# A change to a kernel

A Trainium2 kernel in raw Bass. Each change is traced through the code before it is run; then its result is given, and at the end why.

## The inputs

From the reference program:

~~~python
kernel_name = 'mk_conv_attn_hybrid_d2_conv_nchw256_r4_57004c'
~~~

The reference program's inputs, by name, type and shape:

~~~text
x: float32 [8, 64, 56, 56]
L0_conv_weight: float32 [64, 576]
L1_attn_Wq: float32 [64, 64]
L1_attn_bq: float32 [64]
L1_attn_Wk: float32 [64, 64]
L1_attn_bk: float32 [64]
L1_attn_Wv: float32 [64, 64]
L1_attn_bv: float32 [64]
L1_ffn_gate_w: float32 [64, 16]
L1_ffn_gate_b: float32 [16]
L1_ffn_w1: float32 [16, 64, 128]
L1_ffn_w2: float32 [16, 64, 128]
L1_ffn_w3: float32 [16, 128, 64]
~~~

## The kernel

This version passes the check below. Parts that the changes do not touch are left out, as marked.

~~~python
import concourse.bass as bass
from concourse import mybir
from contextlib import ExitStack
f32 = mybir.dt.float32
f32r = mybir.dt.float32r
i32 = mybir.dt.int32
u32 = mybir.dt.uint32
ALU = mybir.AluOpType
ACT = mybir.ActivationFunctionType
AX = mybir.AxisListType
BATCHES, CHANNELS, SIDE = 8, 64, 56
TOKENS = SIDE * SIDE
ROWS = 8
CHUNK = ROWS * SIDE
CHUNKS = TOKENS // CHUNK
ALL = BATCHES * CHUNKS
TILE = 112
PER = CHUNK // TILE
TILES = TOKENS // TILE
# ... lines 20 to 22 left out
EXPERTS, HIDDEN, TOP = 16, 128, 2
SLOTS = 128
SORTED_MOST = TOP * TOKENS // SLOTS + EXPERTS - 1
SLICE = -(-SORTED_MOST // CHUNKS)
PAIRS = SLICE // 2
# ... lines 28 to 30 left out
ALL_PAIRS = PAIRS * (CHUNKS - 1) + LAST_PAIRS
FX_PARTS = ((0, 3), (3, PAIRS))
OCOLS = CHANNELS + 1
GN_EPS, LN_EPS = 1e-5, 1e-5
ONE = 1
ROWS_MOVED = 16 * TOP * PER
# ... lines 37 to 58 stand in the diff
KEY_TILES = -(-TOKENS // 128)
GIVING = TILES - KEY_TILES
OWN = PER - GIVING
# ... lines 62 to 67 stand in the diff
    engine.wait_ge(sem, value)
    engine.nop(nofuse=True)
def moved(count, parity):
    return (count + 1 - parity) // 2 * ROWS_MOVED
class Link:
    def __init__(self, engine, sem, start):
        self.engine, self.sem, self.start, self.count = engine, sem, start, 0
    def __call__(self, instruction, apart=False):
        instruction.then_inc(self.sem, 1)
        self.count += 1
        (wait_apart if apart else type(self.engine).wait_ge)(self.engine, self.sem, ONE + self.start + self.count)
class At:
    def __init__(self, u, c):
        self.u, self.c, self.static = u, c, isinstance(c, int)
# ... lines 82 to 94 stand in the diff
    def scatters(self):
        return [CHUNKS * (self.u - 1) + c for c in SCATTERS[self.c]] if 0 <= self.u - 1 < BATCHES else []
# ... lines 97 to 105 stand in the diff
        ends = self.n == ALL + LAG["experts"] - 1
        return [At(*divmod(n, CHUNKS)) for n in range(self.n - 1, self.n + ends) if ALL <= n < ALL + LAG["experts"]]
    def combined_before(self):
        return sum(len(At(*divmod(n, CHUNKS)).combines()) for n in range(self.n))
    def batch(self, stage):
        return (self.n - LAG[stage]) // CHUNKS
    def pair_count(self):
        return LAST_PAIRS if self.static and self.chunk("experts") == CHUNKS - 1 else PAIRS
    def pairs_before(self):
        index = self.index("experts")
        return index // CHUNKS * ALL_PAIRS + index % CHUNKS * PAIRS
    def chunk(self, stage):
        return self.index(stage) - CHUNKS * self.batch(stage)
# ... lines 119 to 121 left out
def expert_steps(at):
# ... lines 123 to 126 left out
    here = [k for k, (mine, _) in enumerate(pairs) if mine.n == at.n]
    if here and here[-1] == len(pairs) - 1:
        here += [len(pairs) + k for k in range(3)]
    for place, k in enumerate(here):
# ... lines 131 to 137 left out
def build(nc, x, conv_w, wq, bq, wk, bk, wv, bv, gate_w, gate_b, w1, w2, w3, out):
    def scratch(name, shape):
        return nc.dram_tensor(name, shape, f32, kind="Internal").ap()
    sorted_x = [scratch(f"sorted_x{p}", (2 * ALL_PAIRS * SLOTS, 2 * CHANNELS)) for p in range(2)]
    sorted_y = [scratch(f"sorted_y{p}", (2 * ALL_PAIRS * SLOTS, CHANNELS)) for p in range(2)]
# ... lines 143 to 146 left out
    with ctx:
        def sb(name, shape, dt=f32):
            return ctx.enter_context(nc.sbuf_tensor(name, shape, dt))
# ... lines 150 to 153 left out
        before = sb("before", [TILE, TILE])
# ... lines 155 to 177 left out
        gn_mean, gn_d, gn_q, gn_e, gn_var, gn_rstd, gn_bias = [
            sb(f"gn_{n}", [128, 1]) for n in ("mean", "d", "q", "e", "var", "rstd", "bias")]
        xh = sb("xh", [128, ROWS + 1, SIDE])
# ... lines 181 to 188 stand in the diff
        ln2_c = sb("ln2_c", [TILE, PER, CHANNELS])
        ln_q = sb("ln_q", [TILE, PER, CHANNELS])
        xn = sb("xn", [TILE, PER, 2, CHANNELS], f32r)
# ... lines 192 to 199 stand in the diff
        z_s = sb("z_s", [128, CHUNK])
        row_inv = sb("row_inv", [TILE, PER])
        t_now = sb("t_now", [TILE, PER, CHANNELS])
        xn2 = sb("xn2", [TILE, TILES, 2, CHANNELS], f32r)
# ... lines 204 to 210 left out
        gates = sb("gates", [TILE, 4, 2, TILES])
# ... lines 212 to 226 left out
        slot = sb("slot", [TILE, 4, TOP, TILES], u32)
        fx = sb("fx", [SLOTS, SLICE, 2, CHANNELS])
# ... lines 229 to 237 left out
        got = [[sb(f"got{p}_{m}", [TILE, PER, CHANNELS]) for m in range(TOP)] for p in range(2)]
# ... lines 239 to 245 left out
        ps_y = pb("ps_y", [128, 512])
        ps_z = pb("ps_z", [128, 512])
        started = ctx.enter_context(nc.semaphore("started"))
# ... lines 249 to 261 stand in the diff
        block = ctx.enter_context(nc.Block())
        def cols(c):
# ... lines 264 to 269 stand in the diff
            k = key_tiles(p)
# ... lines 271 to 281 left out
        def _(sp):
# ... lines 283 to 308 left out
            def load_slice(at, part):
                nxt = At(at.next_u, at.next_c) if at.static else None
                active, b, c, count = (at.active("experts"), at.batch("experts"), at.chunk("experts") + 1, PAIRS) \
# ... lines 312 to 384 left out
        def _(pool):
# ... lines 386 to 429 left out
            for p in range(2):
                for c in range(CHUNKS):
                    many = min(SLICE, 2 * ALL_PAIRS - c * SLICE)
                    for half in range(2):
                        g.dma_start(sorted_x[p][c * SLICE * SLOTS:(c * SLICE + many) * SLOTS, half * CHANNELS:(half + 1) * CHANNELS]
# ... lines 435 to 442 stand in the diff
                wait_apart(pool, s["r_xn_ready"], ONE + m + 1)
# ... lines 444 to 486 stand in the diff
            iterations(pool, body)
        @block.scalar
        def _(act):
            a = nc.scalar
            act.wait_ge(started, 1)
            def normed(at):
                n = at.index("pre")
                act.wait_ge(s["gn_scale_ready"], ONE + at.batch("pre") + 1)
                act.wait_ge(s["xh_in"], ONE + (n + 1) * 64)
                act.wait_ge(s["conv_done"], ONE + n)
                parts = [(slice(64 * half, 64 * half + 64), halo(at, half)) for half in range(2)] \
                    if at.c in (0, CHUNKS - 1) else [(slice(0, 128), slice(0, ROWS + 1))]
                for here, rows in parts:
# ... lines 500 to 514 stand in the diff
                n = at.index("pre")
                act.wait_ge(s["xt_done"], ONE + n + 1)
# ... lines 517 to 519 left out
            def turned2(at):
                r = at.index("post")
                act.wait_ge(s["r_t_done"], ONE + r + 1)
                act.wait_ge(s["logit_done"], ONE + r)
                a.activation(xn2T[:], ps_y[:, 0:CHUNK], ACT.Copy).then_inc(s["r_t_ready"], 1)
            def gate_exp(at):
                r = at.index("post")
                act.wait_ge(s["gate_d_ready"], ONE + r + 1)
# ... lines 528 to 533 left out
            def expert(at, name, pair):
                f = at.pairs_before() + pair
                if name == "fx":
                    act.wait_ge(s["fx_t_done"], ONE + f + 1)
                    act.wait_ge(s["h_done"], ONE + f)
                    a.activation(fxT[:], ps_z[:, 0:2 * SLOTS], ACT.Copy).then_inc(s["fxT_ready"], 1)
                elif name == "hidden":
                    act.wait_ge(s["h_done"], ONE + f + 1)
                    act.wait_ge(s["hid_ready"], ONE + f)
                    a.activation(th[:], (ps_x if at.attends else ps_s[f % 2])[:].rearrange("p (t m h) -> p t m h", t=2, m=2)[:, :, 0, :],
                                 ACT.Tanh, scale=0.5).then_inc(s["th_ready"], 1)
                elif name == "turn":
                    act.wait_ge(s["ht_done"], ONE + f + 1)
                    act.wait_ge(s["y_done"], ONE + f)
                    a.activation(hidT[:], (ps_z if at.attends else ps_m[0])[:, 0:2 * SLOTS], ACT.Copy).then_inc(s["ht_ready"], 1)
                elif name == "down":
                    act.wait_ge(s["y_done"], ONE + f + 1)
                    if pair == 0:
                        act.wait_ge(s[f"fy_out{at.index('experts') % 2}"], ONE + at.index("experts") // 2 * 16)
# ... lines 553 to 567 stand in the diff
                for i in range(KEY_TILES):
                    if at.attends:
                        act.wait_ge(s["s_done"], ONE + at.n * KEY_TILES + (i + 1))
                        a.activation(prob[(at.n * KEY_TILES + i) % PROBS][:], ps_s[(at.n * KEY_TILES + i) % 2][:, 0:CHUNK], ACT.Exp).then_inc(s["p_ready"], 1)
                    if i == Z_AFTER and at.active("post"):
                        act.wait_ge(s["pv_done"], ONE + (at.index("post") + 1) * KEY_TILES)
                        act.wait_ge(s["outp_done"], ONE + at.index("post"))
                        a.activation(z_s[:], ps_o[:, 0:CHUNK], ACT.Copy).then_inc(s["z_ready"], 1)
# ... lines 576 to 578 left out
                    for place, k in at.combines():
                        if i == COMBINED_AT[place]:
                            combined(k)
# ... lines 582 to 593 stand in the diff
        def _(dve):
# ... lines 595 to 614 left out
            v.tensor_scalar(qk_hi[:], ps_y[:, 0:128], 0.125, None, ALU.mult).then_inc(s["qk_hi_ready"], 1)
            dve.wait_ge(s["qk_hi_ready"], ONE + 1)
            v.scalar_tensor_tensor(out=qk_lo[:], in0=ps_y[:, 0:128], scalar=0.125, in1=qk_hi[:].bitcast(f32),
                                   op0=ALU.mult, op1=ALU.subtract).then_inc(s["qk_ready"], 1)
            def expert_weights(pair):
                dve.wait_ge(s["w12_in"], ONE + (pair + 1) * 4 * 16)
                for m, raw in enumerate((th, up)):
                    hi, lo = [part[:, bass.ds(pair * 2, 2), m * HIDDEN:(m + 1) * HIDDEN] for part in w12]
                    v.tensor_copy(hi, raw[:]).then_inc(s["w12_link"], 1)
                    dve.wait_ge(s["w12_link"], ONE + pair * 2 + m + 1)
# ... lines 625 to 639 stand in the diff
                    dve.wait_ge(s["image_in"], ONE + CHUNKS * 32)
                    for c in range(CHUNKS):
                        v.bn_stats(gn_stats[:, c, :], first_image[c]).then_inc(s["stats_done"], 1)
                else:
                    dve.wait_ge(s["x_st_in"], ONE + (n - CHUNKS + 1) * 32)
                    v.bn_stats(gn_stats[:, bass.ds(at.c, 1), :].rearrange("p a b -> p (a b)"), x_st[:]).then_inc(s["stats_done"], 1)
# ... lines 646 to 652 left out
            def deviation(b):
# ... lines 654 to 659 left out
            def scale(b):
                link = Link(dve, s["gn_link"], b * 4 + 3)
                dve.wait_ge(s["gn_var_done"], ONE + b + 1)
                v.tensor_scalar(gn_var[:], ps_y[:, 1:2], GN_EPS, None, ALU.add).then_inc(s["gn_var_ready"], 1)
                dve.wait_ge(s["gn_rstd_ready"], ONE + b + 1)
                link(v.tensor_tensor(gn_q[:], gn_mean[:], gn_rstd[:], ALU.mult))
                v.tensor_scalar(gn_bias[:], gn_q[:], -1.0, None, ALU.mult).then_inc(s["gn_scale_ready"], 1)
            def border(at):
                n = at.index("pre")
                if at.c in (0, CHUNKS - 1):
                    dve.wait_ge(s["conv_done"], ONE + n)
                    edge = xg[0:64, 0:1, :] if at.c == 0 else xg[64:128, ROWS:ROWS + 1, :]
                    v.memset(edge, 0.0).then_inc(s["border_ready"], 1)
            def conv(at):
                n = at.index("pre")
                dve.wait_ge(s["conv_done"], ONE + n + 1)
# ... lines 676 to 685 stand in the diff
                dve.wait_ge(s["ln_rstd"], ONE + n + 1)
                if at.c < CHUNKS - 1:
                    parts = [(slice(0, PER), v_s[p][0:TILE, tiles(at.c), KEYS])]
                else:
                    parts = [(slice(0, OWN), v_s[p][0:TILE, KEY_TILES - OWN:KEY_TILES, KEYS]),
                             (slice(OWN, PER), v_give[:, :, KEYS])]
                    dve.wait_ge(s["given"], ONE + at.batch("pre") * (TILE // GIVEN) * 16)
# ... lines 693 to 696 left out
                dve.wait_ge(s["xt_done"], ONE + n)
# ... lines 698 to 700 left out
                for here, token in parts:
                    last = v.tensor_tensor(xn[:, here, 1, KEYS], token, xn[:, here, 0, KEYS].bitcast(f32), ALU.subtract)
# ... lines 703 to 709 stand in the diff
            def reduces(n, which):
                for m in which:
                    dve.wait_ge(s["max_done"], ONE + n * TILES + (m + 1))
                    v.tensor_reduce(max_part[:, m % PER, m // PER:m // PER + 1],
                                    ps_m[m % 2][0:TILE, 0:CHUNK], AX.X, ALU.max).then_inc(s["max_red"], 1)
            def max_total(n):
                dve.wait_ge(s["max_red"], ONE + (n + 1) * TILES)
                dve.wait_ge(s["shiftT_done"], ONE + n)
                v.tensor_reduce(max_neg[:], max_part[:], AX.X, ALU.max, negate=True).then_inc(s["maxneg_ready"], 1)
            def attended(at):
# ... lines 720 to 739 stand in the diff
                    dve.wait_ge(s[f"scattered{(r - CHUNKS) % 2}"], ((r - CHUNKS) // 2 + 1) * ROWS_MOVED)
                dve.wait_ge(s["r_rstd"], ONE + r + 1)
                link = Link(dve, s["xn2_link"], r * 2)
                hi, lo = [xn2[:, tiles(at.chunk("post")), part, :] for part in range(2)]
                link(v.tensor_tensor(ln2_c[:], ln2_c[:], ln2_s[:, 3, :].unsqueeze(2).to_broadcast([TILE, PER, CHANNELS]),
# ... lines 745 to 752 stand in the diff
                                gate_bb[:].unsqueeze(1).to_broadcast([TILE, PER, EXPERTS]), ALU.add)\
                    .then_inc(s["logit_used"], 1)
                wait_apart(dve, s["logit_used"], ONE + r + 1)
# ... lines 756 to 765 stand in the diff
                                           expert_f[:].unsqueeze(1).to_broadcast([TILE, PER, EXPERTS]),
                                           top_f[:, :, m:m + 1].to_broadcast([TILE, PER, EXPERTS]), ALU.is_equal)
                link(last)
            def gates_of(at):
                r, b, here = at.index("post"), at.batch("post"), tiles(at.chunk("post"))
                link = Link(dve, s["gates_link"], r * 2)
                dve.wait_ge(s["gate_e_ready"], ONE + r + 1)
# ... lines 773 to 777 left out
            def route_pick(b):
                dve.wait_ge(s["gate_ready"], ONE + (b + 1) * CHUNKS)
                v.tensor_tensor(picks[:], pick1[:], pick2[:], ALU.add).then_inc(s["picks_ready"], 1)
            def route_total(b, link):
                dve.wait_ge(s["total_done"], ONE + b + 1)
                v.tensor_copy(flat3(in_tile), ps_y[0:TILE, 0:EXPERTS * TILES]).then_inc(s["total_ready"], 1)
                dve.wait_ge(s["total_ready"], ONE + b + 1)
            def route_rank(b, link):
                link(v.tensor_tensor_scan(flat3(upto), not_first[:], flat3(in_tile), 0.0, ALU.mult, ALU.add))
                link(v.tensor_scalar(total_i[:], upto[:, :, TILES - 1], float(SLOTS - 1), None, ALU.add))
                link(v.tensor_tensor(upto[:], upto[:], in_tile[:], ALU.subtract))
                dve.wait_ge(s["rank_done"], ONE + b + 1)
                v.tensor_tensor(flat3(upto), flat3(upto), ps_y[0:TILE, 0:EXPERTS * TILES], ALU.add).then_inc(s["rank_ready"], 1)
                dve.wait_ge(s["rank_ready"], ONE + b + 1)
            def route_runs(b, link):
                shift = SLOTS.bit_length() - 1
                link(v.tensor_scalar(total_i[:], total_i[:], shift, shift, ALU.arith_shift_right, ALU.arith_shift_left))
                link(v.tensor_copy(padded[:], total_i[:]))
                link(v.tensor_tensor_scan(run_end[:], ones[:, 0:EXPERTS], padded[:], 0.0, ALU.mult, ALU.add))
                link(v.tensor_tensor(run_start[:], run_end[:], padded[:], ALU.subtract))
            def route_start(b, link):
                link(v.tensor_tensor(upto[:], upto[:], run_start[:].unsqueeze(2).to_broadcast([TILE, EXPERTS, TILES]), ALU.add))
            def route_slot(b, link, m):
                link(v.tensor_tensor(picks[:], (pick1, pick2)[m][:], upto[:], ALU.mult))
                link(v.tensor_reduce(slot_f[:, m, :], picks[:].rearrange("p e t -> p t e"), AX.X, ALU.add))
            def route_slots(b, link):
                v.tensor_copy(slot[:, b % 4, :, :], slot_f[:]).then_inc(s["slots_ready"], 1)
                dve.wait_ge(s["slots_ready"], ONE + b + 1)
            def route_experts(b, link, part):
                share = SORTED_TILES // 5
                these = slice(part * share, (part + 1) * share)
                ended = flat3(picks)[:, 0:share * EXPERTS].rearrange("p (j e) -> p j e", e=EXPERTS)
                link(v.tensor_tensor(ended, run_end[:].unsqueeze(1).to_broadcast([TILE, share, EXPERTS]),
                                     tile_f[:, these].unsqueeze(2).to_broadcast([TILE, share, EXPERTS]), ALU.is_le))
                link(v.tensor_reduce(tile_expert_f[:, these], ended, AX.X, ALU.add))
                if part == 4:
                    link(v.tensor_scalar(tile_expert_f[:], tile_expert_f[:], float(EXPERTS - 1), None, ALU.min))
                    link(v.tensor_tensor(digits[:], tile_expert_f[:].rearrange("p (a b) -> p a b", b=SLICE),
                                         digit[:].unsqueeze(1).to_broadcast([TILE, CHUNKS, SLICE]), ALU.mult))
                    for m, (first, last) in enumerate(FX_PARTS):
# ... lines 818 to 827 stand in the diff
                    dve.wait_ge(s["th_ready"], ONE + f + 1)
                    both = (ps_x if at.attends else ps_s[f % 2])[:].rearrange("p (t m h) -> p t m h", t=2, m=2)
                    v.scalar_tensor_tensor(out=up[:], in0=th[:], scalar=1.0, in1=both[:, :, 0, :],
                                           op0=ALU.add, op1=ALU.mult).then_inc(s["f_link"], 1)
                    dve.wait_ge(s["f_link"], ONE + f + 1)
                    dve.wait_ge(s["ht_done"], ONE + f)
                    v.tensor_tensor(hid[:], up[:], both[:, :, 1, :], ALU.mult).then_inc(s["hid_ready"], 1)
            def combine(k):
                b, c = divmod(k, CHUNKS)
                dve.wait_ge(s[f"gathered{k % 2}"], (k // 2 + 1) * ROWS_MOVED)
# ... lines 838 to 840 left out
                for m in range(TOP):
                    last = v.tensor_tensor(got[k % 2][m][:], got[k % 2][m][:], gates[:, b % 4, m, tiles(c)].unsqueeze(2)
                                           .to_broadcast([TILE, PER, CHANNELS]), ALU.mult)
                link(last)
# ... lines 845 to 863 stand in the diff
                        if step == i and name in events and at.active(stage):
# ... lines 865 to 867 left out
                            combine(k)
# ... lines 869 to 889 stand in the diff
            iterations(dve, body)
        @block.tensor
        def _(pe):
# ... lines 893 to 908 left out
            def maxima(n, u, which):
                for m in which:
                    if m == 0:
                        pe.wait_ge(s["qa_ready"], ONE + n + 1)
                    if m >= 2:
                        pe.wait_ge(s["max_red"], ONE + n * TILES + (m - 1))
# ... lines 915 to 917 left out
                    if m == TILES - PER:
# ... lines 919 to 925 stand in the diff
                pe.wait_ge(s["maxneg_ready"], ONE + n + 1)
# ... lines 927 to 930 left out
            def scores(at, i):
# ... lines 932 to 934 left out
                    pe.wait_ge(s["q_ready"], ONE + at.n + 1)
# ... lines 936 to 942 stand in the diff
                         start=False, stop=True).then_inc(s["s_done"], 1)
            def weigh(n, u, first):
                if first == 0:
                    pe.wait_ge(s["z_ready"], ONE + n)
                    pe.wait_ge(s["given"], ONE + (u + 1) * (TILE // GIVEN) * 16)
# ... lines 948 to 961 left out
            def conv(at):
# ... lines 963 to 974 left out
            def tokens(at):
# ... lines 976 to 981 left out
            def turned(at):
# ... lines 983 to 990 left out
            def queries(n, u, c):
                bank_y.take(("q_ready", n + 1))
                pe.wait_ge(s["k_ready"], ONE + n + 1)
                for first, last, keys in keys_of(u % 2, c):
                    t.matmul(ps_y[:, first:last], qk_hi[:], keys, start=True, stop=False)
                    done = t.matmul(ps_y[:, first:last], qk_lo[:], keys, start=False, stop=True)
                done.then_inc(s["q_done"], 1)
            def attended(at):
# ... lines 999 to 1005 left out
            def turned2(at):
# ... lines 1007 to 1012 left out
            def gate(at):
                r = at.index("post")
                bank_y.take(("logit_used", r + 1))
                for j in range(PER):
                    last = t.matmul(ps_y[0:TILE, j * EXPERTS:(j + 1) * EXPERTS], xn2T[:, j * TILE:(j + 1) * TILE],
                                    gate_s[:], start=True, stop=True)
                last.then_inc(s["logit_done"], 1)
# ... lines 1020 to 1025 left out
            def mean(at):
# ... lines 1027 to 1031 left out
            def variance(at):
# ... lines 1033 to 1037 left out
            def route_total(b):
                bank_y.take(("total_ready", b + 1))
                pe.wait_ge(s["picks_ready"], ONE + b + 1)
                t.matmul(ps_y[0:TILE, 0:EXPERTS * TILES], ones[:], flat_picks, start=True, stop=True).then_inc(s["total_done"], 1)
            def route_rank(b):
                bank_y.take(("rank_ready", b + 1))
                t.matmul(ps_y[0:TILE, 0:EXPERTS * TILES], before[:], flat_picks, start=True, stop=True).then_inc(s["rank_done"], 1)
            picked = {}
# ... lines 1046 to 1091 left out
            events = {"conv": conv, "tokens": tokens, "turned": turned,
                      "attended": attended, "turned2": turned2, "gate": gate, "mean": mean,
                      "variance": variance}
            def body(at):
                pre, post = (at.index(n) for n in ("pre", "post"))
# ... lines 1097 to 1108 left out
                routes = at.static and at.c == 0 and at.active("post")
                done = 0
                experts = expert_steps(at)
# ... lines 1112 to 1118 stand in the diff
                    if i % GROUP == 1 and first >= 0 and at.attends:
                        weigh(at.n, at.u, first)
                    if i == 1 and at.active("post"):
                        weigh(at.index("post"), at.batch("post"), LAST_GROUP)
# ... lines 1123 to 1130 stand in the diff
                    for place, k in at.combines():
                        if i == COMBINED_AT[place]:
                            combined(k)
                    for step, name, mine, pair in experts:
                        if step == i:
                            expert(mine, name, pair)
# ... lines 1137 to 1154 stand in the diff
    import numpy as np
    import concourse.bacc as bacc
# ... lines 1157 to 1166 left out
~~~

## The check

Each version is built for the chip and then run in the instruction-level simulator with its race detector on. The run must end, and the outputs must be finite and agree with the reference within bounds. A version can fail by a data race, a semaphore race, a deadlock, NaN or inf, wrong values, a read of memory that it has not written, or a refusal by the build. The simulator fills memory that was never written with NaN and refuses most reads of bytes that still belong to an earlier tile.

## Change 1, to the kernel above

~~~diff
--- before.py
+++ after.py
@@ -37,22 +37,25 @@
 assert SLICE % 2 == 0 and TOKENS % CHUNK == 0 and 0 < LAST_PAIRS <= FX_PARTS[0][1]
 LAG = {"pre": -CHUNKS, "post": 1, "experts": CHUNKS + 4}
 SCATTERS = ((0,), (1, 2, 3), (4, 5, 6), (), (), (), ())
-COMBINES = {5: (0, 1), 6: (2, 3), 7: (4, 5), 8: (6,)}
-COMBINE_AT, COMBINED_AT = (10, 16, 22), (11, 18, 23)
+COMBINES = {5: (0, 1), 6: (2, 3), 8: (4, 5), 9: (6,)}
+COMBINE_AT, COMBINED_AT = (0, 18, 21), (2, 21, 23)
 LATE = ALL + 5
 LAST = LATE + 2 * CHUNKS - 1
-STEPS = [(2, "pre", "normed"),
-         (4, "post", "attended"), (4, "post", "residual"), (4, "post", "norm2"), (4, "pre", "conv"), (4, "pre", "convolved"),
-         (6, "held", "hold"), (7, "pre", "tokens"), (7, "post", "apply2"), (8, "post", "turned2"), (8, "pre", "norm1"),
-         (10, "post", "gate"), (11, "post", "picked"), (12, "post", "gate_exp"), (12, "pre", "apply1"),
-         (13, "post", "gates"), (14, "pre", "turned"), (18, "stats", "stats"),
-         (19, "stats", "mean"), (20, "stats", "deviation"), (21, "stats", "variance"), (22, "stats", "scale")]
+STEPS = [(0, "pre", "normed"), (1, "pre", "conv"), (2, "pre", "convolved"), (3, "pre", "tokens"),
+         (4, "post", "attended"), (4, "post", "residual"), (6, "post", "norm2a"), (7, "post", "norm2b"), (8, "post", "apply2"),
+         (9, "stats", "stats"), (10, "post", "turned2"), (10, "pre", "norm1a"), (11, "post", "gate"), (11, "pre", "norm1b"),
+         (12, "post", "logits"), (13, "stats", "mean"), (13, "stats", "deviation"), (14, "stats", "variance"), (14, "stats", "scale"),
+         (14, "pre", "apply1"), (15, "post", "picked"), (16, "pre", "turned"), (16, "post", "compared"), (16, "post", "gate_exp"),
+         (17, "post", "gates")]
 EXPERT_STEPS = sorted(
-    (at + (0, 4, 8, 13, 17)[g], order, name, g) for g in range(PAIRS) for at, order, name in
-    ((1, 1, "fx"), (3, 3, "hidden"), (3, 4, "gated"), (5, 0, "turn"), (7, 2, "down")))
-NEXT_QUERIES = 0
+    (3 + 4 * g + at, order, name, g) for g in range(PAIRS) for at, order, name in
+    ((0, 1, "fx"), (1, 3, "hidden"), (2, 4, "gated"), (3, 0, "turn"), (4, 2, "down")))
+QUERIES = 3
+TOKS = CHUNKS + 2
 KEYS = slice(1, CHANNELS)
-MAX_FROM, MAX_TO = 2, 22
+MAXIMA = (1, 2, 2, 2) + 15 * (1,) + (2, 2, 2)
+MAXIMA_ROUTING = (2, 2, 2, 2, 1, 2, 1, 1, 1, 2, 1, 1, 1, 2) + 7 * (1,)
+MAX_TO = 22
 GROUP = 4
 Z_AFTER = 2
 PROBS = 7
@@ -62,6 +65,7 @@
 GIVEN = 128 - TILE
 FILLED = GIVING * TILE // GIVEN
 LAST_GROUP = KEY_TILES // GROUP * GROUP - GROUP
+assert sum(MAXIMA) == TILES and sum(MAXIMA_ROUTING) == TILES
 assert 0 < GIVING < PER and FILLED <= KEY_TILES - OWN
 SHIFT = 23
 def wait_apart(engine, sem, value):
@@ -82,13 +86,13 @@
         self.n = CHUNKS * u + c
         self.attends = 0 <= u < BATCHES
         self.ahead = self.attends and not (u == BATCHES - 1 and self.static and c == CHUNKS - 1)
+        self.asks = self.attends and self.n + 2 < ALL
+        self.ask_at = 18 if c else 17
         self.next_u = u + 1 if self.static and c == CHUNKS - 1 else u
         self.next_c = 0 if self.static and c == CHUNKS - 1 else c + 1
     def index(self, stage):
         return min(max(self.n - LAG[stage], 0), ALL)
     def active(self, stage):
-        if stage == "held":
-            return self.attends
         if stage == "stats":
             return 0 <= self.u + 2 < BATCHES
         return 0 <= self.n - LAG[stage] < ALL
@@ -97,9 +101,13 @@
     def combines(self):
         if self.n >= LATE:
             return [(2, ALL - 2 * CHUNKS + self.n - LATE)] if self.n <= LAST else []
-        image, place = (self.u - 3, self.c + CHUNKS) if self.c < 2 else (self.u - 2, self.c)
+        image, place = (self.u - 3, self.c + CHUNKS) if self.c < 3 else (self.u - 2, self.c)
         chunks = COMBINES[place] if place in COMBINES and 0 <= image < BATCHES - 2 else ()
         return [(slot + 2 - len(chunks), CHUNKS * image + c) for slot, c in enumerate(chunks)]
+    def moves(self):
+        out = [("scatter", m, j) for m in self.scatters() for j in range(PER)]
+        back = [("gather", k, j) for _, k in At(*divmod(self.n + 1, CHUNKS)).combines() for j in range(PER)]
+        return out + back if self.c else (back + 4 * [("none", 0, 0)])[:8] + out
     def stores(self):
         if self.attends:
             return [self] if self.active("experts") else []
@@ -181,8 +189,7 @@
         x_now = sb("x_now", [128, CHUNK // 2])
         xg = sb("xg", [128, ROWS + 1, PAD])
         x_conv = sb("x_conv", [128, CHUNK // 2])
-        tok = sb("tok", [TILE, TILES, CHANNELS])
-        tok_held = sb("tok_held", [TILE, PER, CHANNELS])
+        tok = sb("tok", [TILE, TOKS * PER, CHANNELS])
         ln_s = sb("ln_s", [TILE, 4, PER])
         ln2_s = sb("ln2_s", [TILE, 4, PER])
         ln_c = sb("ln_c", [TILE, PER, CHANNELS])
@@ -192,8 +199,8 @@
         k_a = [sb(f"k_a{p}", [128, KEY_TILES * 128], f32r) for p in range(2)]
         v_s = [sb(f"v_s{p}", [128, KEY_TILES, CHANNELS]) for p in range(2)]
         v_give = sb("v_give", [TILE, GIVING, CHANNELS])
-        q_a = sb("q_a", [128, 2, CHUNK], f32r)
-        q_b = sb("q_b", [128, 2, CHUNK], f32r)
+        q_a = sb("q_a", [128, QUERIES, CHUNK], f32r)
+        q_b = sb("q_b", [128, QUERIES, CHUNK], f32r)
         prob = [sb(f"prob{i}", [128, CHUNK]) for i in range(PROBS)]
         max_part = sb("max_part", [TILE, PER, CHUNKS])
         max_neg = sb("max_neg", [TILE, PER])
@@ -249,13 +256,13 @@
         names = """weights_in w12_in w_twice wt_done wt_ready aug_link aug_ready qk_prod_done qk_hi_ready qk_ready consts pool_chain
             w12_link w12_ready image_in w3_in x_st_in stats_done gn_link gn_mean_ready gn_mean_done gn_dev_ready gn_var_done
             gn_var_ready gn_rstd_ready gn_scale_ready xh_in xg_ready border_ready
-            conv_done xconv_ready tt_done tok_ready ln_link ln_var ln_rstd xn_link xn_ready given xt_done
+            conv_done xconv_ready tt_done tok_ready ln_link ln_rstd xn_link xn_ready given xt_done
             q_done q_ready k_ready
             qa_ready max_done max_red maxneg_ready shiftT_done shift_ready s_done p_ready pv_done
             z_ready outp_done o_link o_used t_out_dma
-            ln2_link r_var r_rstd xn2_link r_xn_ready r_t_done r_t_ready logit_done r_link gates_link logit_used gate_d_ready gate_e_ready
+            ln2_link r_rstd xn2_link r_xn_ready r_t_done r_t_ready logit_done r_link gates_link logit_used gate_d_ready gate_e_ready
             gate_ready picks_ready total_done total_ready rank_done rank_ready rt_link slots_ready experts_ready
-            held zeroed scattered0 scattered1 fx_a_in fx_b_in fx_t_done fxT_ready h_done th_ready f_link hid_ready ht_done
+            zeroed scattered0 scattered1 fx_a_in fx_b_in fx_t_done fxT_ready h_done th_ready f_link hid_ready ht_done
             ht_ready y_done fy_ready fy_out0 fy_out1 gathered0 gathered1 tc_in0 tc_in1 c_link c_ready c_t_done out_ready
             stored""".split()
         s = {n: ctx.enter_context(nc.semaphore(n)) for n in names}
@@ -264,6 +271,8 @@
             return bass.ds(c * CHUNK, CHUNK)
         def tiles(c):
             return bass.ds(c * PER, PER)
+        def tokens_of(n):
+            return slice(n % TOKS * PER, (n % TOKS + 1) * PER)
         def key_tiles(p):
             return k_a[p][:].rearrange("p (t k) -> p t k", k=128)
         def keys_of(p, c):
@@ -435,8 +444,15 @@
                                     .rearrange("(t p) c -> p t c", p=SLOTS), fy[0][:, 0:many, :])\
                             .then_inc(s["zeroed"], 16)
             pool.wait_ge(s["zeroed"], 4 * 16 * CHUNKS)
-            def scatter(m):
+            def scatter(m, j):
                 b, c = divmod(m, CHUNKS)
+                if j == 0:
+                    scatter_waits(m, b)
+                for k in range(TOP):
+                    g.indirect_dma_start(
+                        out=sorted_x[b % 2], out_offset=bass.IndirectOffsetOnAxis(ap=slot[:, b % 4, k, c * PER + j:c * PER + j + 1], axis=0),
+                        in_=xn2[:, c * PER + j, :, :].bitcast(f32).rearrange("p a c -> p (a c)"), in_offset=None).then_inc(s[f"scattered{m % 2}"], 16)
+            def scatter_waits(m, b):
                 wait_apart(pool, s["slots_ready"], ONE + b + 1)
                 if m >= 2:
                     wait_apart(pool, s[f"scattered{m % 2}"], m // 2 * ROWS_MOVED)
@@ -444,43 +460,39 @@
                 if b >= 2:
                     wait_apart(pool, s["fx_a_in"], ONE + (b - 1) * CHUNKS * 16)
                     wait_apart(pool, s["fx_b_in"], ONE + (b - 1) * (CHUNKS - 1) * 16)
-                for j in range(c * PER, (c + 1) * PER):
-                    for k in range(TOP):
-                        g.indirect_dma_start(
-                            out=sorted_x[b % 2], out_offset=bass.IndirectOffsetOnAxis(ap=slot[:, b % 4, k, j:j + 1], axis=0),
-                            in_=xn2[:, j, :, :].bitcast(f32).rearrange("p a c -> p (a c)"), in_offset=None).then_inc(s[f"scattered{m % 2}"], 16)
-            def gather(k):
+            def gather(k, j):
                 b, c = divmod(k, CHUNKS)
+                if j == 0:
+                    gather_waits(k, b)
+                tile = c * PER + j
+                for m in range(TOP):
+                    g.indirect_dma_start(
+                        out=got[k % 2][m][:, j, :], out_offset=None, in_=sorted_y[b % 2],
+                        in_offset=bass.IndirectOffsetOnAxis(ap=slot[:, b % 4, m, tile:tile + 1], axis=0)).then_inc(s[f"gathered{k % 2}"], 16)
+            def gather_waits(k, b):
                 for parity in range(2):
                     wait_apart(pool, s[f"fy_out{parity}"], ONE + ((b + 1) * CHUNKS + 1 - parity) // 2 * 16)
                 if k >= 1:
                     wait_apart(pool, s["c_ready"], ONE + k - 1)
                 wait_apart(pool, s["slots_ready"], ONE + b + 1)
-                for j in range(PER):
-                    tile = c * PER + j
-                    for m in range(TOP):
-                        g.indirect_dma_start(
-                            out=got[k % 2][m][:, j, :], out_offset=None, in_=sorted_y[b % 2],
-                            in_offset=bass.IndirectOffsetOnAxis(ap=slot[:, b % 4, m, tile:tile + 1], axis=0)).then_inc(s[f"gathered{k % 2}"], 16)
             def norm1(at):
-                wait_apart(pool, s["ln_var"], ONE + at.index("pre") + 1)
+                wait_apart(pool, s["ln_link"], ONE + (at.index("pre") + 1) * 6)
                 g.tensor_tensor(ln_s[:, 3, :], ln_s[:, 2, :], minus_half[0:TILE, :], ALU.pow).then_inc(s["ln_rstd"], 1)
             def norm2(at):
-                wait_apart(pool, s["r_var"], ONE + at.index("post") + 1)
+                wait_apart(pool, s["ln2_link"], ONE + (at.index("post") + 1) * 6)
                 g.tensor_tensor(ln2_s[:, 3, :], ln2_s[:, 2, :], minus_half[0:TILE, :], ALU.pow).then_inc(s["r_rstd"], 1)
             def body(at):
-                early = at.scatters() if at.c else []
-                early = early[:1] if at.attends else early
-                for m in early:
-                    scatter(m)
-                if at.active("post"):
-                    norm2(at)
-                if at.active("pre"):
-                    norm1(at)
-                for _, k in At(*divmod(at.n + 1, CHUNKS)).combines():
-                    gather(k)
-                for m in at.scatters()[len(early):]:
-                    scatter(m)
+                moves = at.moves()
+                for place in range(max(len(moves), 5)):
+                    if place == 3 and at.active("post"):
+                        norm2(at)
+                    if place == 4 and at.active("pre"):
+                        norm1(at)
+                    for kind, chunk, j in moves[place:place + 1]:
+                        if kind == "scatter":
+                            scatter(chunk, j)
+                        elif kind == "gather":
+                            gather(chunk, j)
                 if at.active("stats") and at.static and at.c == CHUNKS - 1:
                     wait_apart(pool, s["gn_var_ready"], ONE + at.u + 3)
                     g.tensor_tensor(gn_rstd[:], gn_var[:], minus_half[:, 0:1], ALU.pow).then_inc(s["gn_rstd_ready"], 1)
@@ -500,15 +512,12 @@
                     last = a.activation(xg[here, rows, 1:1 + SIDE], xh[here, rows, :], ACT.Identity,
                                         bias=gn_bias[here, :], scale=gn_rstd[here, :])
                 last.then_inc(s["xg_ready"], 1)
-            def hold(at):
-                wait_apart(act, s["o_used"], ONE + at.n)
-                a.activation(tok_held[:], tok[:, tiles(at.c), :], ACT.Copy).then_inc(s["held"], 1)
             def tokens(at):
                 n = at.index("pre")
-                if at.attends:
-                    act.wait_ge(s["held"], ONE + at.n + 1)
+                if n >= TOKS:
+                    act.wait_ge(s["o_used"], ONE + n - TOKS + 1)
                 wait_apart(act, s["tt_done"], ONE + n + 1)
-                a.activation(tok[:, tiles(at.c), :].rearrange("p (h j) c -> p h j c", h=2),
+                a.activation(tok[:, tokens_of(n), :].rearrange("p (h j) c -> p h j c", h=2),
                              ps_y[0:TILE, 0:PER * CHANNELS].rearrange("p (j h c) -> p h j c", j=2, h=2), ACT.Copy)\
                     .then_inc(s["tok_ready"], 1)
             def turned(at):
@@ -553,15 +562,15 @@
                     a.activation(fy[at.index("experts") % 2][:, 2 * pair:2 * pair + 2, :],
                                  (ps_x if at.attends else ps_m[1])[:, 0:2 * CHANNELS].rearrange("p (t c) -> p t c", c=CHANNELS),
                                  ACT.Copy, scale=0.5).then_inc(s["fy_ready"], 1)
-            events = {"normed": normed, "hold": hold, "tokens": tokens, "turned": turned,
+            events = {"normed": normed, "tokens": tokens, "turned": turned,
                       "turned2": turned2, "gate_exp": gate_exp}
             def next_queries(n):
                 act.wait_ge(s["q_done"], ONE + n + 1)
-                a.activation(q_a[:, bass.ds(n % 2, 1), :].rearrange("p a c -> p (a c)"), ps_y[:, 0:CHUNK], ACT.Copy)\
+                a.activation(q_a[:, bass.ds(n % QUERIES, 1), :].rearrange("p a c -> p (a c)"), ps_y[:, 0:CHUNK], ACT.Copy)\
                     .then_inc(s["qa_ready"], 1)
             def next_shift(n):
                 wait_apart(act, s["shiftT_done"], ONE + n + 1)
-                a.activation(q_a[0:1, bass.ds(n % 2, 1), :].rearrange("p a c -> p (a c)"), ps_y[0:1, 0:CHUNK], ACT.Copy)\
+                a.activation(q_a[0:1, bass.ds(n % QUERIES, 1), :].rearrange("p a c -> p (a c)"), ps_y[0:1, 0:CHUNK], ACT.Copy)\
                     .then_inc(s["shift_ready"], 1)
             def body(at):
                 experts = expert_steps(at)
@@ -582,12 +591,13 @@
                     for step, name, mine, pair in experts:
                         if step == i:
                             expert(mine, name, pair)
-                    if i == NEXT_QUERIES and at.ahead:
-                        next_queries(at.n + 1)
+                    if i == at.ask_at and at.asks:
+                        next_queries(at.n + 2)
                     if i == SHIFT and at.ahead:
                         next_shift(at.n + 1)
                 if at.u == -1 and at.static and at.c == CHUNKS - 1:
                     next_queries(0)
+                    next_queries(1)
                     next_shift(0)
             iterations(act, body)
         @block.vector
@@ -625,15 +635,15 @@
                     last = v.tensor_tensor(lo, raw[:], hi.bitcast(f32), ALU.subtract)
                 last.then_inc(s["w12_ready"], 1)
                 dve.wait_ge(s["w12_ready"], ONE + pair + 1)
-            def layer_norm(link, source, var_sem, ln_c, ln_s):
+            def centre(link, source, ln_c, ln_s):
                 link(v.tensor_reduce(ln_s[:, 0, :], source, AX.X, ALU.add))
                 link(v.tensor_scalar(ln_s[:, 1, :], ln_s[:, 0, :], 1.0 / CHANNELS, None, ALU.mult))
                 link(v.tensor_tensor(ln_c[:], source, ln_s[:, 1, :].unsqueeze(2).to_broadcast([TILE, PER, CHANNELS]),
                                      ALU.subtract))
+            def spread(link, ln_c, ln_s):
                 link(v.tensor_tensor(ln_q[:], ln_c[:], ln_c[:], ALU.mult))
                 link(v.tensor_reduce(ln_s[:, 1, :], ln_q[:], AX.X, ALU.add))
-                v.tensor_scalar(ln_s[:, 2, :], ln_s[:, 1, :], 1.0 / CHANNELS, LN_EPS, ALU.mult, ALU.add)\
-                    .then_inc(s[var_sem], 1)
+                v.tensor_scalar(ln_s[:, 2, :], ln_s[:, 1, :], 1.0 / CHANNELS, LN_EPS, ALU.mult, ALU.add).then_inc(link.sem, 1)
             def stats(at):
                 n = at.n + 2 * CHUNKS
                 if at.u == -2:
@@ -676,10 +686,12 @@
                 dve.wait_ge(s["tt_done"], ONE + n)
                 v.tensor_tensor(x_conv[:], ps_z[:, 0:CHUNK // 2], x_now[:], ALU.add)\
                     .then_inc(s["xconv_ready"], 1)
-            def norm1(at):
+            def norm1a(at):
                 n = at.index("pre")
                 dve.wait_ge(s["tok_ready"], ONE + n + 1)
-                layer_norm(Link(dve, s["ln_link"], n * 5), tok[:, tiles(at.c), :], "ln_var", ln_c, ln_s)
+                centre(Link(dve, s["ln_link"], n * 6), tok[:, tokens_of(n), :], ln_c, ln_s)
+            def norm1b(at):
+                spread(Link(dve, s["ln_link"], at.index("pre") * 6 + 3), ln_c, ln_s)
             def apply1(at):
                 n, p = at.index("pre"), at.batch("pre") % 2
                 link = Link(dve, s["xn_link"], n * 2)
@@ -703,7 +715,7 @@
                 last.then_inc(s["xn_ready"], 1)
             def next_queries(n):
                 dve.wait_ge(s["qa_ready"], ONE + n + 1)
-                here = bass.ds(n % 2, 1)
+                here = bass.ds(n % QUERIES, 1)
                 flat = lambda ap: ap.rearrange("p a c -> p (a c)")
                 v.tensor_tensor(flat(q_b[:, here, :]), ps_y[:, 0:CHUNK], flat(q_a[:, here, :]).bitcast(f32), ALU.subtract)\
                     .then_inc(s["q_ready"], 1)
@@ -720,20 +732,21 @@
                 r = at.index("post")
                 dve.wait_ge(s["outp_done"], ONE + r + 1)
                 dve.wait_ge(s["t_out_dma"], ONE + r * 16)
-                dve.wait_ge(s["held"], ONE + r + 1)
                 o = ps_y[0:TILE, 0:PER * OCOLS].rearrange("p (t c) -> p t c", c=OCOLS)
                 v.reciprocal(row_inv[:], o[:, :, CHANNELS]).then_inc(s["o_link"], 1)
                 dve.wait_ge(s["o_link"], ONE + r + 1)
                 for j in range(PER):
                     last = v.scalar_tensor_tensor(
                         out=t_now[:, j, :], in0=o[:, j, 0:CHANNELS], scalar=row_inv[:, j:j + 1],
-                        in1=tok_held[:, j, :],
+                        in1=tok[:, r % TOKS * PER + j, :],
                         op0=ALU.mult, op1=ALU.add)
                 last.then_inc(s["o_used"], 1)
-            def norm2(at):
+            def norm2a(at):
                 r = at.index("post")
                 dve.wait_ge(s["o_used"], ONE + r + 1)
-                layer_norm(Link(dve, s["ln2_link"], r * 5), t_now[:], "r_var", ln2_c, ln2_s)
+                centre(Link(dve, s["ln2_link"], r * 6), t_now[:], ln2_c, ln2_s)
+            def norm2b(at):
+                spread(Link(dve, s["ln2_link"], at.index("post") * 6 + 3), ln2_c, ln2_s)
             def apply2(at):
                 r = at.index("post")
                 if r >= CHUNKS:
@@ -745,8 +758,8 @@
                                      ALU.mult))
                 link(v.tensor_copy(hi, ln2_c[:]))
                 v.tensor_tensor(lo, ln2_c[:], hi.bitcast(f32), ALU.subtract).then_inc(s["r_xn_ready"], 1)
-            def gate(at):
-                r, b, here = at.index("post"), at.batch("post"), tiles(at.chunk("post"))
+            def logits(at):
+                r = at.index("post")
                 dve.wait_ge(s["logit_done"], ONE + r + 1)
                 link = Link(dve, s["r_link"], r * 4)
                 v.tensor_tensor(logit[:], ps_y[0:TILE, 0:PER * EXPERTS].rearrange("p (t e) -> p t e", e=EXPERTS),
@@ -756,10 +769,14 @@
                 for j in range(PER):
                     last = v.max(top8[:, j, :], logit[:, j, :])
                 link(last, True)
+            def picked(at):
+                link = Link(dve, s["r_link"], at.index("post") * 4 + 1)
                 for j in range(PER):
                     last = v.max_index(top8_i[:, j, :], top8[:, j, :], logit[:, j, :])
                 v.tensor_tensor(gate_d[:], top8[:, :, 1], top8[:, :, 0], ALU.subtract).then_inc(s["gate_d_ready"], 1)
                 link(last)
+            def compared(at):
+                here, link = tiles(at.chunk("post")), Link(dve, s["r_link"], at.index("post") * 4 + 2)
                 link(v.tensor_copy(top_f[:], top8_i[:, :, 0:TOP]))
                 for m, pick in enumerate((pick1, pick2)):
                     last = v.tensor_tensor(pick[:, :, here].rearrange("p e t -> p t e"),
@@ -818,10 +835,6 @@
                         one = v.tensor_reduce(code_f[:, :, m], digits[:, :, 2 * first:2 * last], AX.X, ALU.add)
                     link(one)
                     v.tensor_copy(codes[:, b % 4, :, :], code_f[:]).then_inc(s["experts_ready"], 1)
-            ROUTE = {14: route_total, 15: route_rank, 16: route_runs, 17: route_start, 18: lambda b, l: route_slot(b, l, 0),
-                     19: lambda b, l: route_slot(b, l, 1),
-                     **{20 + k: (lambda b, l, k=k: route_experts(b, l, k)) for k in range(5)}}
-            route_links = {}
             def expert(at, name, pair):
                 f = at.pairs_before() + pair
                 if name == "gated":
@@ -845,19 +858,22 @@
                 link(v.tensor_tensor(first[:], first[:], second[:], ALU.add))
                 dve.wait_ge(s["c_t_done"], ONE + k)
                 v.tensor_tensor(t_out[:, :, 0:CHANNELS], tc[k % 2][:], first[:], ALU.add).then_inc(s["c_ready"], 1)
-            events = {"normed": border, "convolved": conv, "norm1": norm1,
-                      "apply1": apply1, "residual": attended, "norm2": norm2, "apply2": apply2, "picked": gate,
+            events = {"normed": border, "convolved": conv, "norm1a": norm1a, "norm1b": norm1b,
+                      "apply1": apply1, "residual": attended, "norm2a": norm2a, "norm2b": norm2b, "apply2": apply2,
+                      "logits": logits, "picked": picked, "compared": compared,
                       "gates": gates_of,
                       "stats": stats, "deviation": last_of_image(deviation), "scale": last_of_image(scale)}
             def body(at):
-                routes = at.static and at.c == 0 and at.active("post")
+                routes = at.c == 0 and at.active("post")
                 b = at.batch("post")
+                codes_at = {4: 0, 5: 1, 9: 2, 13: 3, 17: 4} if at.c == 3 and 0 <= at.u - 1 < BATCHES else {}
                 done = 0
+                codes_link = Link(dve, s["rt_link"], (at.u - 1) * 25 + 12)
                 link = Link(dve, s["rt_link"], b * 25)
                 experts = expert_steps(at)
                 for i in range(KEY_TILES):
                     if at.ahead:
-                        reach = max_reach(i)
+                        reach = max_reach(at, i)
                         reduces(at.n + 1, range(done, reach))
                         done = reach
                     for step, stage, name in STEPS:
@@ -869,21 +885,33 @@
                     for step, name, mine, pair in experts:
                         if step == i:
                             expert(mine, name, pair)
+                    if i in codes_at:
+                        route_experts(at.u - 1, codes_link, codes_at[i])
                     if i == 3 and at.u == -1:
                         expert_weights(at.c)
-                    if routes and i == 13:
-                        route_pick(b)
-                    if routes and i == 20:
-                        route_slots(b, link)
-                    if routes and i in ROUTE:
-                        ROUTE[i](b, link)
-                    if i == NEXT_QUERIES and at.ahead:
-                        next_queries(at.n + 1)
+                    if i == at.ask_at + 1 and at.asks:
+                        next_queries(at.n + 2)
                     if i == MAX_TO and at.ahead:
                         max_total(at.n + 1)
-                assert not routes or link.count == 25, link.count
+                    if routes and i == 17:
+                        route_pick(b)
+                    if routes and i == 19:
+                        route_total(b, link)
+                    if routes and i == 20:
+                        route_rank(b, link)
+                    if routes and i == 21:
+                        route_runs(b, link)
+                        route_start(b, link)
+                    if routes and i == 22:
+                        route_slot(b, link, 0)
+                    if routes and i == 23:
+                        route_slot(b, link, 1)
+                    if routes and i == 24:
+                        route_slots(b, link)
+                assert not routes or link.count == 12, link.count
                 if at.u == -1 and at.static and at.c == CHUNKS - 1:
                     next_queries(0)
+                    next_queries(1)
                     reduces(0, range(TILES))
                     max_total(0)
                     expert_weights(CHUNKS)
@@ -919,7 +947,7 @@
                         pe.wait_ge(s["k_ready"], ONE + (u + 1) * CHUNKS)
                     for first, last, keys in keys_of(u % 2, kb):
                         done = t.matmul(ps_m[m % 2][0:TILE, first:last],
-                                        q_a[:, bass.ds(n % 2, 1), j * TILE:(j + 1) * TILE].rearrange("p a c -> p (a c)"),
+                                        q_a[:, bass.ds(n % QUERIES, 1), j * TILE:(j + 1) * TILE].rearrange("p a c -> p (a c)"),
                                         keys, start=True, stop=True)
                     done.then_inc(s["max_done"], 1)
             def shift(n):
@@ -936,7 +964,7 @@
                 t_of = at.n * KEY_TILES + i
                 if t_of >= 2:
                     pe.wait_ge(s["p_ready"], ONE + t_of - 1)
-                keys, now = slice(i * 128, (i + 1) * 128), bass.ds(at.n % 2, 1)
+                keys, now = slice(i * 128, (i + 1) * 128), bass.ds(at.n % QUERIES, 1)
                 t.matmul(ps_s[t_of % 2][:, 0:CHUNK], k_a[p][:, keys], q_a[:, now, :].rearrange("p a c -> p (a c)"),
                          start=True, stop=False)
                 t.matmul(ps_s[t_of % 2][:, 0:CHUNK], k_a[p][:, keys], q_b[:, now, :].rearrange("p a c -> p (a c)"),
@@ -1112,7 +1140,7 @@
                 for i in range(KEY_TILES):
                     if at.attends:
                         scores(at, i)
-                    reach = max_reach(i)
+                    reach = max_reach(at, i)
                     if at.ahead:
                         maxima(at.n + 1, at.next_u, range(done, min(done + 1, reach)))
                     first = i - 1 - GROUP
@@ -1123,8 +1151,8 @@
                     if at.ahead:
                         maxima(at.n + 1, at.next_u, range(min(done + 1, reach), reach))
                         done = reach
-                    if i == NEXT_QUERIES and at.ahead:
-                        queries(at.n + 1, at.next_u, at.next_c)
+                    if i == at.ask_at and at.asks:
+                        queries(at.n + 2, *divmod(at.n + 2, CHUNKS))
                     for step, stage, name in STEPS:
                         if step == i and name in events and at.active(stage):
                             events[name](at)
@@ -1137,18 +1165,19 @@
                     if i == SHIFT and at.ahead:
                         bank_y.take()
                         shift(at.n + 1)
-                    if routes and i == 14:
+                    if routes and i == 19:
                         route_total(at.batch("post"))
-                    if routes and i == 15:
+                    if routes and i == 20:
                         route_rank(at.batch("post"))
                 if at.u == -1 and at.static and at.c == CHUNKS - 1:
                     queries(0, 0, 0)
+                    queries(1, 0, 1)
                     maxima(0, 0, range(TILES))
                     bank_y.take()
                     shift(0)
             iterations(pe, body)
-def max_reach(i):
-    return min(TILES, max(0, -(-(i - MAX_FROM + 1) * TILES // (MAX_TO - MAX_FROM))))
+def max_reach(at, i):
+    return sum((MAXIMA if at.c else MAXIMA_ROUTING)[:i + 1])
 INPUTS = ["x", "L0_conv_weight", "L1_attn_Wq", "L1_attn_bq", "L1_attn_Wk", "L1_attn_bk", "L1_attn_Wv", "L1_attn_bv",
           "L1_ffn_gate_w", "L1_ffn_gate_b", "L1_ffn_w1", "L1_ffn_w2", "L1_ffn_w3"]
 def kernel(**inputs):
~~~

### Trace

1. Inventory, in diff order.
 - Constants: `COMBINES` keys 5,6,8,9; `COMBINE_AT` (0,18,21); `COMBINED_AT` (2,21,23); new `STEPS` and `EXPERT_STEPS`; `QUERIES`=3, `TOKS`=9; the `MAXIMA` tables.
 - `At`: `asks`, `ask_at`, `combines`, `moves`.
 - Buffers: `tok` becomes a 9-chunk ring, `tok_held` goes, `q_a`/`q_b` get 3 slots.
 - Semaphores: `ln_var`, `r_var`, `held` go.
 - Pool: scatter and gather are split by j, and `norm2`/`norm1` sit at places 3 and 4.
 - ACT: `hold` removed, `tokens` waits `o_used`, queries are asked two chunks ahead.
 - DVE: `centre`/`spread`; `logits`/`picked`/`compared`; routing split over c=0 and c=3.
 - PE: same query and routing moves.

2. Does the `tok` ring overwrite a live chunk? Iteration n writes chunk n+7 into slot (n+7)%9, which held chunk n-2. `act.wait_ge(s["o_used"], ONE + n - TOKS + 1)` with index n+7 asks for n-1 increments, so r=0..n-2 are finished. First trip needing it: chunk 9 at iteration 2 waits for one increment, given by `attended` r=0 in iteration 1, step 4. Last: chunk 55 at iteration 48 waits 47, made in iteration 47. `attended` reads `r % TOKS * PER + j`, the slot written at iteration r-7, and DVE already waited `tok_ready` for it in `norm1a`. The removed `held` waits protected only the deleted copy.

3. Query ring. Iteration n reads `q_a[n%3]` in scores and `q_a[(n+1)%3]` in maxima, and writes (n+2)%3, last used by chunk n-1. ACT waits `q_done` n+3, a PE increment after those reads; the skill's TensorE page says matmuls complete in program order. Row 0 is rewritten by `next_shift(n+1)` after `shiftT_done`, which follows the maxima and DVE's subtraction into `q_b`. Start: queries 0 and 1 are both issued in the last u=-1 body on PE, ACT and DVE. End: iteration 53 asks for 55; 54 and 55 ask for none. No index is skipped.

4. Maxima counts: `MAXIMA` is 7+15+6=28 over 22 entries; `MAXIMA_ROUTING` is 21+7=28 over 21. Both finish before `MAX_TO`=22. At c=6, m=24 needs all keys of the next image. The cumulative sum is 22 at i=18, 24 at 19, 26 at 20, so the `k_ready` wait comes at step 20, after `turned` at 16. That wait can be met.

5. Layer norm semaphores. `centre` gives 3 links, `spread` 2 links plus `then_inc(link.sem, 1)`: 6. Starts are n*6 and n*6+3, and Pool waits (n+1)*6. No increment of chunk n+1 can come before `apply1`, which waits `ln_rstd`. The `ln_q` scratch is shared by `norm2b` (7) and `norm1b` (11), but its reduce is linked before reuse. `r_link`: logits 1, picked 2, compared 3 and 4, matching r*4.

6. Routing. At c=0, `gates` is at 17 and then `route_pick`; total 19, rank 20, and so on. Links: rank 3, runs 4, start 1, slots 4 = 12, as asserted. The code part: 5*2 + min + digits + one link = 13, giving 25, and `codes_link` starts at 12. `picks` and `run_end` are not rewritten between c=0 and c=3. Experts of image u-1 begin at 7(u-1)+11 = 7u+4, one iteration after the codes at 7u+3. SP's body is left out, so the place of its prefetch in 7u+3 relative to other loads is not known.

7. Does Pool deadlock with DVE? c=5: gather(2) j=0 waits for combine(0), DVE step 0 of that iteration; norm2 precedes place 3 and norm1 precedes place 4, where gather(3) waits for combine(1) at step 18. `apply2` at 8 and `apply1` at 14 therefore have their rstd. c=0: up to 8 gathers whose combines ended at c=6; with no gathers, 4 fillers keep both norms ahead of the scatter, which waits for `slots_ready` at DVE step 24. c=1: 12 scatters whose slots are ready, then gather(6) needing combine(4) at step 0. c=4: gather(0) needs every `fy_out` of the image; the last experts ran at c=3. c=6: no moves, then `gn_rstd` after `gn_var_ready` at step 14, with norm1 fed at 11. No cycle.

8. `xn2` reuse: `apply2` for chunk c-1 waits on the scatter of the previous image, issued at c=0 for chunk 0, c=1 for 1 to 3, c=2 for 4 to 6; always an earlier iteration than its use. Each parity semaphore rises 128 per chunk, and scatter(m) waits m-2 first, so the thresholds stay unambiguous.

9. `ps_y` order on PE: combined 2, tokens 3, attended 4, turned2 10, gate 11, mean 13, variance 14, turned 16, queries 17/18, routing 19/20, combined 21, shift 23. Consumers: ACT 2, 3; DVE 4; ACT 10; DVE 12, 13, 14; ACT 16; ACT then DVE for queries (DVE at `ask_at + 1`, so 18 before routing at 19). At c=0 no normal combine exists, since place 7 left `COMBINES`. DVE combine at 18 waits `c_t_done` from PE step 2 or an earlier iteration. No reversal.

10. `ps_z`: conv moves to step 1. The last turn of the previous iteration (22) is read before `down` at 23 can run, by `ht_ready`. PE fx at 3 follows `tokens`, whose operand `x_conv` is DVE's output from reading `ps_z`. Expert order stays hidden, turn, fx of the next pair, down; hidden(g+1) at 8+4g follows down(g) at 7+4g, so `ps_x` keeps its order.

11. Late combines: image 5 chunk 6 is k=41 at n=58; LATE gives k=42 at n=61. None is missed or doubled. Combine at step 0 now needs `tc_in` early; the issuing SP lines are left out.

12. Space: `tok` adds 9216-8192=1024 bytes, queries 2*1792=3584; 4608 more bytes per partition. The total cannot be formed from the printed lines.

13. Weighing: the printed counts and orders all close. The riskiest new access is the `tok` ring write, closed by `act.wait_ge(s["o_used"], ONE + n - TOKS + 1)`. What remains is a possible cycle through SP's hidden order, from combine at step 0 or the prefetch at c=3. The forecast is a pass.

Verdict before the run: it passes the check (chance of passing: 73 in 100).

### Result

The version passed the check. It also gave the right result on a Trainium2 chip.

## Why change 1 passed

A near version deadlocked:

~~~text
DeadlockException: Deadlock detected!
simulate(): machine quiescent with 17 timeline(s) still parked — deadlock:
  core 0 I-14886: parked on SemWait { wait: SyncWait { sync_type: semaphore, id: 158, ant_name: Some("r_rstd"), wait_mode: sem_ge_imm, wait_value: Some(8), wait_reg: None }, receive_overhead_ns: 7 }
  core 0 I-2395: parked on SemWait { wait: SyncWait { sync_type: semaphore, id: 176, ant_name: Some("slots_ready"), wait_mode: sem_ge_imm, wait_value: Some(2), wait_reg: None }, receive_overhead_ns: 8 }
[cut]
~~~

From that version to this one:

~~~diff
--- before.py
+++ after.py
@@ -108,5 +108,5 @@
         out = [("scatter", m, j) for m in self.scatters() for j in range(PER)]
         back = [("gather", k, j) for _, k in At(*divmod(self.n + 1, CHUNKS)).combines() for j in range(PER)]
-        return out + back if self.c else back + out
+        return out + back if self.c else (back + 4 * [("none", 0, 0)])[:8] + out
     def stores(self):
         if self.attends:
@@ -484,13 +484,13 @@
             def body(at):
                 moves = at.moves()
-                for place in range(max(len(moves), 6)):
+                for place in range(max(len(moves), 5)):
                     if place == 3 and at.active("post"):
                         norm2(at)
-                    if place == 5 and at.active("pre"):
+                    if place == 4 and at.active("pre"):
                         norm1(at)
                     for kind, chunk, j in moves[place:place + 1]:
                         if kind == "scatter":
                             scatter(chunk, j)
-                        else:
+                        elif kind == "gather":
                             gather(chunk, j)
                 if at.active("stats") and at.static and at.c == CHUNKS - 1:
~~~

The easiest place to break is Pool's order at c=0. At n=7 `moves()` has no gathers, because `combines()` for n=8 gives image -2. It has four scatter moves of chunk 0, and `scatter_waits` needs `slots_ready` at `ONE + b + 1` = 2. DVE raises that in `route_slots` at step 24 of the same body, after `apply2` at step 8, which needs `r_rstd` from Pool's `norm2`.

The near version returned `back + out`, so the scatter stood at place 0 and `norm2` at place 3. Its message fits: `r_rstd` at 8 is `ONE + r + 1` with r=6, the post chunk of iteration 7, and `slots_ready` at 2 is b=0. The waiters are likely DVE and Pool; the message names no engines.

The line `(back + 4 * [("none", 0, 0)])[:8] + out` puts the scatter at place 4 or later. `norm2` runs at place 3. `norm1`, moved from place 5 to 4, runs before the move at that place. With eight gathers nothing is padded, and they need only combines 0 to 3 of their image, done by c=6.

The rule comes from the code: Pool issues its waits in program order, so a wait fed late in the DVE body must follow the results which that body needs earlier.

The trace in hindsight. The forecast was right. Step 7 decided it: "with no gathers, 4 fillers keep both norms ahead of the scatter", with `slots_ready` tied to DVE step 24. That is the near version's cycle, although step 13 named the `tok` ring as the riskiest access instead. The recount agrees for the maxima (28 and 28), the links (12 and 13), the ring thresholds and the 4608 bytes. Steps 6 and 11 left SP's order open, and step 12 left the space total open, all on left-out lines. The pass settles that SP's order does not deadlock in the simulated run and that the build finds space; the chip run gave the right result.

To carry over. When one engine's moves are split and interleaved with small steps that feed another engine, check every iteration kind, above all the one with an empty list, for a wait fed late in the other engine's body that stands before those small steps.
